# A change to a kernel

A Trainium2 kernel in raw Bass. Each change is traced through the code before it is run; then its result is given, and at the end why.

## The kernel

This version passes the check below. Parts that the changes do not touch are left out, as marked.

~~~python
from contextlib import ExitStack
import concourse.bass as bass
from concourse import mybir
F32 = mybir.dt.float32
BF16 = mybir.dt.bfloat16
I32 = mybir.dt.int32
ALU = mybir.AluOpType
ACT = mybir.ActivationFunctionType
AX = mybir.AxisListType
P = 128
T = 8192
NT = T // P
NB = 32
E = 8
C = 128
HID = 512
SL = 256
NX0 = 2 * T // SL + E - 1
NX1 = 2 * T // SL
CAP = 2048
QSLOT = [0, 0, 1, 1, 0, 2]
KSLOT = [0, 1, 0, 1, 2, 0]
NEG = -1.0e30
NH = NB * 16
KS = 12
NF = 3
MOE_AFTER = 9
def view(ap, off, dims):
    return bass.AP(tensor=ap.tensor, offset=ap.offset + off, ap=[list(ap.ap[0])] + [list(d) for d in dims])
def bcast(ap, axis, n):
    v = ap.unsqueeze(axis)
    shape = list(v.shape)
    shape[axis] = n
    return v.to_broadcast(shape)
class Order:
    def __init__(self, engine, sem):
        self.engine, self.sem, self.n = engine, sem, 0
    def mark(self, instruction):
        instruction.then_inc(self.sem, 1)
        self.n += 1
        return self.n
    def wait(self, n=None):
        self.engine.wait_ge(self.sem, self.n if n is None else n)
# ... lines 44 to 47 left out
def split_steps(n):
    b, h = n // 16, n % 16
    return [(b + 2, x, h - 3 * x) for x in range(4) if b + 2 < NB and 0 <= h - 3 * x <= 6]
def post_step(n):
    b, k = (n - 21) // 16, (n - 21) % 16
    return (b, k) if 0 <= b < NB and k < 12 else (None, None)
def stack_counts(b):
    before = range(b % 2, b + 1, 2)
    return (sum(192 if x > MOE_AFTER + 1 else 288 for x in before), sum(96 if x > MOE_AFTER + 1 else 0 for x in before))
def final_starts():
    starts, f = {}, 0
    for b in range(MOE_AFTER + 1, NB):
        for g in (0, 2):
            if f <= max(MOE_AFTER, b - 2):
                starts[f] = 8 * b + g
                f += 1
    for k in range(f, NB):
        starts[k] = 8 * NB + 2 + k - f
    return starts
FINAL = final_starts()
def final_steps(t):
    return [(f, t - FINAL[f]) for f in range(NB) if 1 <= t - FINAL[f] <= 6]
def barrier(e, s, upto):
    e.drain().then_inc(s.bar, 1)
    e.wait_ge(s.bar, upto)
def memory(nc, ctx, a, out):
    m = Mem()
    def sbx(stack, name, shape, dt=F32):
        return stack.enter_context(nc.sbuf_tensor("s_" + name, shape, dt))
    def sb(name, shape, dt=F32):
        return sbx(ctx, name, shape, dt)
    m.a = a
    m.PS = [ctx.enter_context(nc.psum_tensor(f"ps{k}", [P, 512], F32)) for k in range(8)]
    m.xd0 = nc.dram_tensor("xd0", (NX0 * SL, C), F32, kind="Internal").ap()
    m.yd0 = nc.dram_tensor("yd0", (NX0 * SL, C), F32, kind="Internal").ap()
    m.xd1 = nc.dram_tensor("xd1", (NX1 * SL + 2 * T, C), F32, kind="Internal").ap()
    m.yd1 = nc.dram_tensor("yd1", (NX1 * SL, C), F32, kind="Internal").ap()
    m.x1d = nc.dram_tensor("x1d", (T, C), F32, kind="Internal").ap().rearrange("(i p) c -> p i c", p=P)
# ... lines 86 to 99 left out
    m.scl = sb("scl", [P, 2])
# ... lines 101 to 112 left out
    def routing(stack, nm, mem=None):
        r = Mem()
        r.O = sbx(stack, nm + "O", [P, 2, NT, E])
        r.O2 = r.O[:].rearrange("p k i e -> p (k i) e")
        r.low = sbx(stack, nm + "low", [P, P])
        r.ones = sbx(stack, nm + "ones", [P, P])
        SA, TS = mem if mem else (sbx(stack, nm + x, [P, 2 * NT, E]) for x in ("SA", "TS"))
        r.SA, r.TS = SA[:, :, :], TS[:, :, :]
        r.pos = sbx(stack, nm + "pos", [P, 2 * NT])
        r.sf = sbx(stack, nm + "sf", [P, 2 * NT])
        r.base = sbx(stack, nm + "base", [P, 4, E])
        return r
# ... lines 125 to 136 left out
    m.r0.sc = m.SC
    fs.close()
    m.K6 = [[sb(f"K6{k}{h}", [P, 8, 512], BF16) for h in range(2)] for k in range(2)]
    m.PQ = [sb(f"PQ{k}", [P, 2, 3, 512], BF16) for k in range(2)]
    m.Q6 = [sb("Q60", [P, 8, 512], BF16)]
# ... lines 142 to 157 left out
    es.close()
    at = ExitStack()
    m.Q6.append(sbx(at, "Q61", [P, 8, 512], BF16))
    m.VM = [sbx(at, f"VM{k}", [P, 2 * 1024 + 64]) for k in range(2)]
    m.S1 = [sbx(at, f"S1{k}", [P, 384]) for k in range(5)]
    m.PP = [sbx(at, f"PP{k}", [P, 384]) for k in range(3)]
    m.YT = sbx(at, "YT", [P, 256])
    m.XB = sbx(at, "XB", [P, 2, C])
    m.YG = sbx(at, "YG", [P, 2, 2, C])
# ... lines 167 to 174 left out
    taken = [0]
    def from_rs(shape, dt=F32):
        n = shape[0] * (shape[1] if len(shape) == 2 else 1)
        w = n if dt == F32 else n // 2
        v = rs_words[:, taken[0]:taken[0] + w]
        taken[0] += w
        if dt != F32:
            v = v.bitcast(dt)
        return v.rearrange("p (a b) -> p a b", a=shape[0]) if len(shape) == 2 else v
    m.W1 = from_rs([3, P])
    m.OW = from_rs([2, P])
    m.OB = from_rs([C])
    m.BC = from_rs([64])
    m.MQ = from_rs([2, P], BF16)
    m.AUG = from_rs([16, P], BF16)
    m.MVt = [from_rs([256], BF16) for k in range(2)]
# ... lines 191 to 198 left out
    m.Q7 = [m.Q6[0][:].rearrange("p g n -> p (g n)")[:, 2048 * k:2048 * k + 2048].rearrange("p (g n) -> p g n", g=8)
            for k in range(2)]
    m.PR = [m.PQ[k][:].rearrange("p a b n -> p (a b n)")[:, 0:2304].rearrange("p (a n) -> p a n", a=3)
            for k in range(2)]
    bt = ExitStack()
    m.VN = [sbx(bt, f"VN{k}", [P, 4 * 2 * 576 + 64]) for k in range(2)]
    m.PX = [sbx(bt, f"PX{k}", [P, 512]) for k in range(3)]
    m.YC = sbx(bt, "YC", [P, 512])
    m.small1 = sbx(bt, "small1", [P, 2 * NT])
    m.mx = sbx(bt, "mx", [P, NT])
    m.r1 = routing(bt, "r1", [m.SS[:, 8 + 8 * k:16 + 8 * k, :].rearrange("p a (i e) -> p (a i) e", e=E) for k in range(2)])
    m.r1.sc = m.LG
    bt.close()
    xn_words = m.XN[:].rearrange("p i c -> p (i c)")
    def carver():
        used = [0]
        def carve(shape):
            n = 1
            for d in shape:
                n *= d
            v = xn_words[:, used[0]:used[0] + n]
            used[0] += n
            return v.rearrange("p (a b) -> p a b", a=shape[0]) if len(shape) == 2 else v
        return carve
# ... lines 223 to 239 left out
def semaphores(nc, ctx):
    s = Sems()
    def sem(name):
        return ctx.enter_context(nc.semaphore(name))
    s.bar = sem("barrier")
    s.v_seq, s.p_seq, s.a_seq = sem("v_seq"), sem("p_seq"), sem("a_seq")
    s.const, s.upb, s.sw, s.zero, s.w0, s.c1, s.bb = (sem("l_" + n) for n in ("const", "upb", "sw", "zero", "w0", "c1", "bb"))
# ... lines 247 to 260 left out
    s.vproj, s.vm, s.sc1, s.ev1, s.mask, s.sc2, s.prod, s.pv, s.yt = (sem(n) for n in (
        "vproj", "vm", "sc1", "ev1", "mask", "sc2", "prod", "pv", "yt"))
# ... lines 263 to 267 left out
    s.z1, s.kwin, s.vwin, s.kq, s.khi, s.kres, s.kmid, s.klo = (sem(n) for n in (
        "z1", "kwin", "vwin", "kq", "khi", "kres", "kmid", "klo"))
    s.su = [sem(f"l_su{k}") for k in range(2)]
    s.sq = [sem(f"l_sq{k}") for k in range(2)]
    s.scl_a, s.scl, s.val, s.vn, s.max, s.maxv, s.neg, s.mturn, s.mvt = (sem(n) for n in (
        "scl_a", "scl", "val", "vn", "max", "maxv", "neg", "mturn", "mvt"))
    s.sc, s.ex, s.wv, s.yc, s.rec, s.bc, s.yn, s.o1, s.given = (sem(n) for n in (
        "sc", "ex", "wv", "yc", "rec", "bc", "yn", "o1", "given"))
    s.zg = [sem(f"l_zg{k}") for k in range(NF)]
    s.zx = [sem(f"l_zx{k}") for k in range(NF)]
    s.out = [sem(f"l_out{k}") for k in range(NF)]
# ... lines 279 to 294 left out
def stack_queries(e, m, sem, b):
    k = b % 2
    for p_ in range(6):
        e.dma_start(m.Q7[k][16 * p_:16 * p_ + 16, :, :],
                    m.PR[k][:, QSLOT[p_]:QSLOT[p_] + 1, 0:256]).then_inc(sem, 16)
def stack_second(e, m, s, b):
# ... lines 301 to 305 left out
    else:
        e.wait_ge(s.sc, 8 * (b - 1))
    if b <= MOE_AFTER + 1:
        stack_queries(e, m, s.su[k], b)
# ... lines 310 to 313 left out
def expert_rows(e, m, s, x, n):
    X, Y = s.X[n], s.Y[n]
    def load(i):
        if i >= x.NXB:
            e.wait_ge(s.turn, x.base + i - x.NXB + 1)
        e.dma_start(x.X[i % x.NXB][:], x.xr[i]).then_inc(X[i % x.NXB], 16)
    def store(i):
        e.wait_ge(s.y, x.base + i + 1)
        e.dma_start(x.yr[i], x.Y[i % 2][:]).then_inc(Y[i % 2], 16)
# ... lines 323 to 332 left out
def sync_program(e, m, s):
# ... lines 334 to 338 left out
    e.dma_start(m.sbu[:], a["sb_up"].rearrange("(p j) -> p j", j=4)).then_inc(s.sw, 16)
    e.dma_start(m.sbd[:], a["sb_down"].partition_broadcast(P)).then_inc(s.sw, 16)
    e.wait_ge(s.zero_ready, 1)
    for k in range(8):
# ... lines 343 to 358 left out
    for n in range(NH + 20):
# ... lines 360 to 362 left out
        if n == 16 * 24:
            e.wait_ge(s.norm, 30)
            e.wait_ge(s.x1d[0], 16 * 11)
            e.wait_ge(s.x1d[1], 16 * 10)
            for d, src in ((m.W1, a["w1a"].rearrange("c (m n) -> c m n", m=3)),
                           (m.OW[0:64], a["o_w"].rearrange("(g p) n -> p g n", g=2)),
                           (m.OB, a["o_b"].partition_broadcast(P)), (m.BC, a["c_bc"]),
                           (m.MQ, a["c_mq"].bitcast(BF16).rearrange("p (h n) -> p h n", h=2)),
                           (m.AUG, a["c_aug"].bitcast(BF16).rearrange("p (h n) -> p h n", h=16)),
                           (m.MVt[0][0:64, :], a["c_mv"].bitcast(BF16)), (m.MVt[1][0:64, :], a["c_mv"].bitcast(BF16))):
                e.dma_start(d, src).then_inc(s.c1, 16)
        pb, k = post_step(n)
        if k == 4:
# ... lines 376 to 409 left out
def scatter_tile(e, m, xd, sem, i):
    for k in range(2):
        e.indirect_dma_start(out=xd, out_offset=bass.IndirectOffsetOnAxis(ap=m.slots[:, k, i:i + 1], axis=0),
                             in_=m.XN[:, i, :], in_offset=None).then_inc(sem, 16)
# ... lines 414 to 417 left out
    def load(i):
        k = i % x.NWB
        if i >= x.NWB:
            e.wait_ge(s.edown, i - x.NWB + 1)
        for h, src in ((0, up), (1, down)):
            e.indirect_dma_start(out=x.W[k][:, h, :], out_offset=None, in_=src,
                                 in_offset=bass.IndirectOffsetOnAxis(ap=m.idxw[:, i:i + 1], axis=0)).then_inc(s.W[0][k], 16)
        if i >= 5:
            e.wait_ge(s.y, i - 4)
        e.indirect_dma_start(out=m.DBt[i % 5][:], out_offset=None, in_=a["down_b"],
                             in_offset=bass.IndirectOffsetOnAxis(ap=m.idxb[:, i:i + 1], axis=0)).then_inc(s.W[0][k], 16)
# ... lines 429 to 432 left out
    src, dst = m.XT[:], m.XK.rearrange("p q n -> p (q n)")
# ... lines 434 to 444 left out
def gpsimd_program(e, m, s):
# ... lines 446 to 462 left out
    for n in range(NH + 20):
# ... lines 464 to 470 left out
        if n == 16 * 24:
# ... lines 472 to 474 left out
            for x in (m.XK, m.XV, m.MS[0][0], m.MS[0][1], m.MS[1][0], m.MS[1][1]):
                e.memset(x, 0.0).then_inc(s.z1, 1)
        if n < NH:
            for sb, x, k in split_steps(n):
# ... lines 479 to 486 left out
        pb, k = post_step(n)
# ... lines 488 to 501 left out
    barrier(e, s, 19)
    for k in range(2):
        e.memset(m.VN[k][:], 0.0).then_inc(s.z1, 1)
        e.wait_ge(s.z1, 7 + 2 * k)
        for q in range(8):
            i = e.memset(view(m.VN[k][:], q * 576 + 64, [[73, 8], [1, 1]]), 1.0)
        i.then_inc(s.z1, 1)
    for t in range(8 * NB + 12):
        b, g = t // 8, t % 8
        if g == 0 and MOE_AFTER + 1 <= b < NB - 1:
            e.wait_ge(s.kmid, b + 2)
            e.wait_ge(s.klo, b + 2)
            e.wait_ge(s.sc, 8 * b)
            stack_queries(e, m, s.sq[(b + 1) % 2], b + 1)
        if g < 2 and b + 3 < NB:
# ... lines 517 to 533 left out
def route_act(e, m, s, r, layer):
    for k in range(2):
        bank = m.PS[7 if layer == 0 else 6]
        e.wait_ge(s.cnt, 2 * layer + k + 1)
        e.wait_ge(s.wgt, layer + 1)
        e.copy(r.TS[:, k * NT:(k + 1) * NT, :].rearrange("p i e -> p (i e)"), bank[:]).then_inc(s.cnt_sb, 1)
        yield
def route_consts(e, m, s, r):
    e.dma_start(r.low[:], m.a["c_low"]).then_inc(s.const, 16)
    e.dma_start(r.ones[:], m.a["c_ones"]).then_inc(s.const, 16)
def split_act(e, m, s, i, k):
# ... lines 545 to 547 left out
    if k == 3:
        if b < 2:
            e.wait_ge(s.rq_v, i + 1)
        else:
            e.wait_ge(s.rq_p, i - 7)
            e.wait_ge(s.st[b % 2], 288 * (b // 2))
        e.copy(out, rq[:]).then_inc(s.hi, 1)
    if k == 5:
        if b >= 2 and x < 2:
            e.wait_ge(s.sub_p, 2 * (b - 2) + x + 1)
        else:
            e.wait_ge(s.sub_v, sub_v_count(i))
        e.copy(out, rq[:]).then_inc(s.mid, 1)
def sub_v_count(i):
    b, x = i // 4, i % 4
    return i + 1 if b < 2 else 8 + 2 * (b - 2) + x - 1
def value_copy(e, m, s, b):
    dst = view(m.VM[b % 2][:], 0, [[512, 4], [72, 8], [1, 8]])
    src = m.PS[6][:, 0:256].rearrange("p (g h d) -> p g h d", g=4, h=8)
    e.wait_ge(s.vproj, b + 1)
    e.wait_ge(s.zvm, 2)
    if b >= 2:
        e.wait_ge(s.pv, 16 * (b - 1))
    e.copy(dst, src).then_inc(s.vm, 1)
def value_windows(e, m, s, b, step):
    src, dst = m.XT[:], m.XV.rearrange("p q n -> p (q n)")
    if step == 0:
        e.wait_ge(s.z1, 6)
        e.wait_ge(s.xt, 17 + b)
        if b >= 1:
            e.wait_ge(s.val, b)
        e.copy(view(dst, 0, [[128, 4], [1, 64]]), view(src, b * 256, [[0, 4], [4, 64]]))
    for q in (0, 1) if step == 0 else (2, 3):
        lo, n = max(64 * q - 8, 0), 20 - 2 * (q in (0, 3))
        o = 128 * q + 64 + (6 if q == 0 else 0)
        i = e.copy(view(dst, o, [[3, n], [1, 3]]), view(src, b * 256 + lo + 1, [[4, n], [1, 3]]))
        if q == 3:
            i.then_inc(s.vwin, 1)
def split_second_act(e, m, s, b, step):
    k = b % 2
    if step == 0:
        e.wait_ge(s.kq, b + 1)
        if b < 2:
            e.wait_ge(s.st[k], 288 * (NB // 2))
        else:
            su, sq = stack_counts(b - 2)
            e.wait_ge(s.su[k], su)
            if sq:
                e.wait_ge(s.sq[k], sq)
        bank = m.PS[6 if b < 2 else 5]
        e.copy(m.PR[k][:, 0, 256:768], bank[:]).then_inc(s.khi, 1)
        e.copy(m.PR[k][:, 0, 0:256], m.PS[7][:, 0:256]).then_inc(s.khi, 1)
    if step == 2:
        e.wait_ge(s.kres, 2 * b + 2)
        e.copy(m.PR[k][:, 1, :], m.R1).then_inc(s.kmid, 1)
def value_pad(e, m, s, b):
    dst = view(m.VN[b % 2][:], 0, [[576, 8], [80, 8], [1, 8]])
    src = m.PS[6][:].rearrange("p (g h d) -> p g h d", g=8, h=8)
    e.wait_ge(s.val, b + 1)
    e.wait_ge(s.z1, 8 + 2 * (b % 2))
    if b >= 2:
        e.wait_ge(s.wv, 8 * (b - 1))
    e.copy(dst, src).then_inc(s.vn, 1)
def maximum_copy(e, m, s, b):
    e.wait_ge(s.mturn, b + 1)
    if b >= 2:
        e.wait_ge(s.sc, 8 * (b - 1))
    e.copy(m.MVt[b % 2][64:128, :], m.PS[7][64:128, 256:384].bitcast(BF16)).then_inc(s.mvt, 1)
def expert_act(e, m, s, x, n, func, bias):
    if n == 0:
# ... lines 618 to 620 left out
    def load(i):
        if n == 1 and i % 8 == 0:
            w = i // 8
            if w >= 2:
                e.wait_ge(s.edown, x.base + 8 * (w - 1))
            e.dma_start(x.W[w % 2][:, 0, :], m.a["w1"][w]).then_inc(s.W[1][w % 2], 16)
            e.dma_start(x.W[w % 2][:, 1, :], m.a["w2"][w].rearrange("(p j) n -> p (j n)", j=4)).then_inc(s.W[1][w % 2], 16)
# ... lines 628 to 636 left out
def scalar_program(e, m, s):
    a = m.a
    for dst, src in ((m.ident[:], a["c_ident"]), (m.small[:], a["c_small"]), (m.wgA[:, 0, :], a["g0"]),
                     (m.wgA[:, 1, :], a["g1"]), (m.bias8[:], a["bias"].partition_broadcast(P)),
                     (m.scl[:], a["us"].partition_broadcast(P))):
        e.dma_start(dst, src).then_inc(s.const, 16)
    e.wait_ge(s.const, 96)
    e.copy(m.identb[:], m.ident[:])
    e.dma_start(m.upb[:], a["up_b"].rearrange("e (p j) -> p e j", j=4)).then_inc(s.upb, 16)
    for g in range(16):
        e.wait_ge(s.xpose, g + 1)
        e.copy(m.XT[:, g * 512:g * 512 + 512], m.PS[g % 2][:]).then_inc(s.xt, 1)
    e.wait_ge(s.gate, 1)
    e.activation(m.SC[:], m.SC[:], ACT.Exp, scale=-1.0).then_inc(s.gate_exp, 1)
    e.wait_ge(s.sw, 64)
    for g in range(16):
# ... lines 653 to 671 left out
    for n in range(NH + 20):
        b, h = n // 16, n % 16
        if n < NH:
            e.wait_ge(s.sc1, n + 1)
            if n >= 5:
                e.wait_ge(s.prod, n - 4)
            e.mul(m.S1[n % 5][:], m.PS[n % 2][:, 0:384], 1.0 / 64.0).then_inc(s.ev1, 1)
        if 6 <= n < NH + 6 and (n - 6) % 16 == 15:
            yb = (n - 6) // 16
            e.wait_ge(s.pv, 16 * yb + 16)
            if yb >= 1:
                e.wait_ge(s.oproj, yb)
            e.copy(m.YT[:], m.PS[4][:, 0:256]).then_inc(s.yt, 1)
        pb, k = post_step(n)
        if k == 2:
            e.wait_ge(s.u, pb + 1)
            if pb >= 1:
                e.wait_ge(s.gated, pb)
            e.activation(m.EX[:], m.U[:], ACT.Tanh, scale=0.5).then_inc(s.tanh, 1)
        if k == 9:
            e.wait_ge(s.xpose, 17 + pb)
            e.copy(m.XT[:, pb * 256:pb * 256 + 256], m.PS[5][:, 256:512]).then_inc(s.xt, 1)
        if k == 11:
            e.wait_ge(s.lg1, pb + 1)
            e.copy(m.LG[:, 2 * pb:2 * pb + 2, :].rearrange("p c n -> p (c n)"), m.PS[5][:, 0:2 * E]).then_inc(s.lg_sb, 1)
        if n < NH:
            for sb, x, k in split_steps(n):
# ... lines 699 to 708 left out
    barrier(e, s, 19)
    e.activation(m.scl[:, 1:2], m.scl[:, 0:1], ACT.Exp, scale=-1.0).then_inc(s.scl_a, 1)
    value_pad(e, m, s, 0)
    gate = gate_act(e, m, s)
    e.wait_ge(s.scl, 1)
    for t in range(8 * NB + 12):
        b, g = t // 8, t % 8
        if b < NB:
            e.wait_ge(s.sc, t + 1)
            if t >= 3:
                e.wait_ge(s.wv, t - 2)
            e.activation(m.PX[t % 3][:], m.PS[2 + t % 2][:], ACT.Exp, scale=m.scl[:, 0:1]).then_inc(s.ex, 1)
            if b + 2 < NB and g in (0, 2) and b != MOE_AFTER + 1:
                split_second_act(e, m, s, b + 2, g)
            if b + 1 < NB and g < 2:
                value_windows(e, m, s, b + 1, g)
        for f, k in final_steps(t):
            if k == 5:
                e.wait_ge(s.fcomb, f + 1)
                if f >= NF:
                    e.wait_ge(s.fex, f - NF + 1)
                e.activation(m.ZE[f % NF], m.ZU[f % NF], ACT.Tanh, scale=0.5).then_inc(s.ftanh, 1)
        for _ in range(3):
            next(gate, None)
        if g == 7 and b < NB:
            if b + 1 < NB:
                value_pad(e, m, s, b + 1)
                maximum_copy(e, m, s, b + 1)
            e.wait_ge(s.wv, 8 * b + 8)
            if b >= 1:
                e.wait_ge(s.o1, b)
            e.copy(m.YC[0:72, :], m.PS[4][0:72, :]).then_inc(s.yc, 1)
        if t == 8 * (MOE_AFTER + 1) - 1:
            split_second_act(e, m, s, b + 3, 0)
            split_second_act(e, m, s, b + 3, 2)
# ... lines 744 to 746 left out
def gate_act(e, m, s):
    e.dma_start(m.small1[:], m.a["c_tok"]).then_inc(s.const, 16)
    yield
    e.wait_ge(s.gate, 2)
    e.activation(m.LG[:], m.LG[:], ACT.Exp).then_inc(s.gate_exp, 1)
    yield
    yield
    route_consts(e, m, s, m.r1)
    for _ in range(12):
        yield
    yield from route_act(e, m, s, m.r1, 1)
def route_dve(e, m, s, o, r, layer):
    O, O2, SA, TS, pos, sf, base = r.O, r.O2, r.SA, r.TS, r.pos, r.sf, r.base
    c1, s2 = SA[:, 0:NT, :], SA[:, NT:2 * NT, :]
# ... lines 761 to 805 left out
    src, dst, d = SA, TS, 1
# ... lines 807 to 810 left out
        src, dst, d = dst, src, 2 * d
        yield
    ex, inc = src, dst
# ... lines 814 to 816 left out
    bank = m.PS[7 if layer == 0 else 6]
# ... lines 818 to 887 left out
def gate_first(e, m, s, o):
    sc, base = m.SC, m.r0.base
# ... lines 890 to 911 left out
    UB = m.UB
# ... lines 913 to 926 left out
    mx, sc = m.mx, m.LG
# ... lines 928 to 940 left out
def statistics(e, m, s, o, i0, n, src, w6, tmp):
    done = [o.mark(e.bn_stats(w6[:, k, :], src[:, k, :])) for k in range(n)]
    for k in range(n):
        o.wait(done[k])
        last = e.bn_aggr(m.mv[:, i0 + k, :], w6[:, k, :])
    o.mark(last)
    o.wait()
    e.tensor_scalar(tmp[:, 0:n], m.mv[:, i0:i0 + n, 1], 1e-5, None, ALU.add).then_inc(s.var, 1)
def normalise(e, m, s, i0, n, src):
    for k in range(n):
        i = e.tensor_scalar(m.XN[:, i0 + k, :], src[:, k, :], m.mv[:, i0 + k, 0:1], m.rstd[:, i0 + k:i0 + k + 1],
                            ALU.subtract, ALU.mult)
    i.then_inc(s.norm, 1)
# ... lines 954 to 1017 left out
def split_second_dve(e, m, s, b, step):
    k = b % 2
    if step == 1:
        bank = m.PS[6 if b < 2 else 5]
        e.wait_ge(s.khi, 2 * b + 1)
        e.tensor_tensor(m.R1[:, 256:768], bank[:], m.PR[k][:, 0, 256:768], ALU.subtract).then_inc(s.kres, 1)
        e.wait_ge(s.khi, 2 * b + 2)
        e.tensor_tensor(m.R1[:, 0:256], m.PS[7][:, 0:256], m.PR[k][:, 0, 0:256], ALU.subtract).then_inc(s.kres, 1)
    if step == 3:
        e.wait_ge(s.kmid, b + 1)
        e.tensor_tensor(m.PR[k][:, 2, :], m.R1, m.PR[k][:, 1, :], ALU.subtract).then_inc(s.klo, 1)
def maxima_dve(e, m, s, b, k):
    hf, hq = k // 4, k % 4
    e.wait_ge(s.max, 8 * b + k + 1)
    e.tensor_reduce(m.MM[b % 2][:, hf, 4 * hq:4 * hq + 4], m.PS[k % 2][:].rearrange("p (x n) -> p x n", x=4),
                    AX.X, ALU.max).then_inc(s.maxv, 1)
def negate(e, m, s, o, b):
    k = b % 2
    MM, MR = m.MM[k], m.MR[k]
# ... lines 1037 to 1042 left out
        dst = [m.MS[k][hf][:, 64 + 16 * part:80 + 16 * part] for hf in range(2)]
# ... lines 1044 to 1053 left out
def second_post_dve(e, m, s, b, g):
    YC = m.YC
    if g == 1:
        e.wait_ge(s.yc, b + 1)
        e.reciprocal(YC[64:72, :], YC[64:72, :]).then_inc(s.rec, 1)
    if g == 5:
        e.wait_ge(s.bc, b + 1)
        e.tensor_tensor(YC[0:64, :], YC[0:64, :], m.PS[6][0:64, :], ALU.mult).then_inc(s.yn, 1)
    if g == 7:
        o = 2 * (b % KS)
        e.wait_ge(s.o1, b + 1)
        if b >= KS:
            e.wait_ge(s.taken, b - KS + 1)
        e.tensor_tensor(m.SS[:, o:o + 2, :], m.PS[6][:, 0:256].rearrange("p (c n) -> p c n", c=2), bcast(m.OB, 1, 2),
                        ALU.add).then_inc(s.given, 1)
def expert_dve(e, m, s, x, n, bias):
    if n == 1:
        e.wait_ge(s.bb, 32)
    def turned(i):
        e.wait_ge(s.turn, x.base + i + 1)
        if x.base + i >= 2:
            e.wait_ge(s.eup, 4 * (x.base + i - 1))
        e.tensor_copy(x.XG[i % 2][:], m.PS[6 + i % 2][:, 0:SL]).then_inc(s.xg, 1)
    def result(i):
        e.wait_ge(s.edown, x.base + i + 1)
        if n == 0:
            e.wait_ge(s.W[0][i % x.NWB], 48 * (i // x.NWB + 1))
        if i >= 2:
            e.wait_ge(s.Y[n][i % 2], 16 * (i // 2))
        e.tensor_tensor(x.Y[i % 2][:], m.PS[4 + i % 2][:, 0:SL].rearrange("p (t c) -> p t c", t=2),
                        bcast(bias(i), 1, 2), ALU.add).then_inc(s.y, 1)
# ... lines 1085 to 1091 left out
def vector_program(e, m, s):
    o = Order(e, s.v_seq)
    e.memset(m.pw[:], -0.5)
    def norm_statistics(k):
        e.wait_ge(s.x[k], 16)
        if k >= 2:
            e.wait_ge(s.rstd, k - 1)
        statistics(e, m, s, o, 8 * k, 8, m.XN[:, 8 * k:8 * k + 8, :], m.w6[k % 2], m.tmp[k % 2])
# ... lines 1100 to 1127 left out
    barrier(e, s, 14)
    e.memset(m.Q6[1][:], 0.0).then_inc(s.zq, 1)
    for n in range(NH + 20):
        b, h = n // 16, n % 16
        if 4 <= n < NH + 4:
            i = n - 4
            e.wait_ge(s.mask, i + 1)
            e.wait_ge(s.sc2, i + 1)
            if i >= 3:
                e.wait_ge(s.pv, i - 2)
            e.tensor_tensor(m.PP[i % 3][:], m.PS[2 + i % 2][:, 0:384], m.S1[i % 5][:], ALU.mult).then_inc(s.prod, 1)
        pb, pk = post_step(n)
        splits = split_steps(n) if n < NH else []
        for sb, x, k in splits:
# ... lines 1142 to 1159 left out
    o.wait()
    e.tensor_scalar(m.scl[:, 0:1], m.scl[:, 1:2], 8.0 ** -0.5, None, ALU.mult).then_inc(s.scl, 1)
    gate = gate_second(e, m, s, o)
    for t in range(8 * NB + 12):
# ... lines 1164 to 1173 left out
        for f, k in final_steps(t):
            z = f % NF
            U, ZG = m.ZU[z], m.ZG[z]
# ... lines 1177 to 1209 left out
def counts(e, m, s, r, layer, mat, sem, k):
    bank = m.PS[7 if layer == 0 else 6]
    e.wait_ge(s.onehot, layer + 1)
    e.wait_ge(s.const, (128, 176)[layer])
    e.matmul(bank[:], mat[:], r.O[:, k, :, :].rearrange("p i e -> p (i e)"), start=True, stop=True).then_inc(sem, 1)
# ... lines 1215 to 1217 left out
    pb = m.PS[6 + x % 2]
# ... lines 1219 to 1229 left out
def values_pe(e, m, s, b):
    if b == 0:
        e.wait_ge(s.rt, 7)
    elif b + 1 < NB:
        e.wait_ge(s.rt, 4 * (b + 1) + 3)
    else:
        e.wait_ge(s.vm, b)
    for c in range(2):
        i = e.matmul(m.PS[6][:, c * P:(c + 1) * P], m.XT[:, b * 256 + c * P:b * 256 + (c + 1) * P], m.W0[:, 8, :],
                     start=True, stop=True)
    i.then_inc(s.vproj, 1)
# ... lines 1241 to 1260 left out
        i.then_inc(s.lg1, 1)
def project(e, m, s, b):
    e.wait_ge(s.kwin, b + 1)
    e.wait_ge(s.c1, 128)
    if b == 0:
        e.wait_ge(s.vm, NB)
        e.wait_ge(s.rt, 4 * NB)
    else:
        e.wait_ge(s.kres, 2 * b)
    e.matmul(m.PS[6 if b < 2 else 5][:], m.W1[:, 1, :], m.XK.rearrange("p q n -> p (q n)"), start=True, stop=True)
    e.matmul(m.PS[7][:, 0:256], m.W1[:, 0, :], m.XT[:, b * 256:b * 256 + 256], start=True, stop=True).then_inc(s.kq, 1)
def values_second(e, m, s, b):
    e.wait_ge(s.vwin, b + 1)
    if b == 0:
        e.wait_ge(s.kres, 4)
    elif b == 1:
        e.wait_ge(s.cnt_sb, 4)
    else:
        e.wait_ge(s.given, b - 1)
    for q in range(4):
        i = e.matmul(m.PS[6][:, q * P:(q + 1) * P], m.XV[:, q, :], m.W1[:, 2, :], start=True, stop=True)
    i.then_inc(s.val, 1)
def stacked(e, s, b):
    su, sq = stack_counts(b)
    e.wait_ge(s.su[b % 2], su)
    if sq:
        e.wait_ge(s.sq[b % 2], sq)
def maxima_pe(e, m, s, b, k):
    x2, hf, hq = b % 2, k // 4, k % 4
    pb = m.PS[k % 2]
    stacked(e, s, b)
    e.wait_ge(s.c1, 128)
    if b == 0 and k < 2:
        e.wait_ge(s.ev1, NH)
    else:
        e.wait_ge(s.maxv, 8 * b + k - 1)
    e.matmul(pb[:], m.identb[:], bcast(m.MQ[:, hf, :], 1, 4), start=True, stop=False, skip_group_check=True)
    for x in range(4):
        h = 4 * hq + x
        for q2 in range(2):
            qb = 2 * hf + q2
            i = e.matmul(pb[64 * q2:64 * q2 + 64, x * P:(x + 1) * P], m.Q7[x2][:, h // 2, qb * 64:qb * 64 + 64],
                         m.K6[x2][h % 2][:, h // 2, qb * P:(qb + 1) * P], start=False, stop=(x == 3), skip_group_check=True)
    i.then_inc(s.max, 1)
def turn_max(e, m, s, b):
    e.wait_ge(s.neg, b + 1)
    if b >= 1:
        e.wait_ge(s.mvt, b)
    for hf in range(2):
        i = e.transpose(m.PS[7][:, 256 + hf * 64:256 + hf * 64 + 64].bitcast(BF16), m.MS[b % 2][hf], m.identb[:])
    i.then_inc(s.mturn, 1)
def second_scores(e, m, s, b, g):
    k, n, pb = b % 2, 8 * b + g, m.PS[2 + g % 2]
    stacked(e, s, b)
    e.wait_ge(s.mvt, b + 1)
    if n >= 2:
        e.wait_ge(s.ex, n - 1)
    for x in range(2):
        e.matmul(pb[:, x * 256:(x + 1) * 256], m.AUG[:, 2 * g + x, :], m.MVt[k], start=True, stop=False, skip_group_check=True)
        for qb in range(4):
            i = e.matmul(pb[:, x * 256 + qb * 64:x * 256 + qb * 64 + 64], m.K6[k][x][:, g, qb * P:(qb + 1) * P],
                         m.Q7[k][:, g, qb * 64:qb * 64 + 64], start=False, stop=True, skip_group_check=True)
    i.then_inc(s.sc, 1)
def weigh(e, m, s, b, g):
    n = 8 * b + g
    e.wait_ge(s.ex, n + 1)
    e.wait_ge(s.vn, b + 1)
    if b >= 1:
        e.wait_ge(s.yc, b)
    for x in range(2):
        G, hh = (2 * g + x) // 8, (2 * g + x) % 8
        for qb in range(4):
            o = qb * 1152 + G * 576 + hh * 72
            i = e.matmul(m.PS[4][0:72, G * 256 + qb * 64:G * 256 + qb * 64 + 64], m.VN[b % 2][:, o:o + 72],
                         m.PX[n % 3][:, x * 256 + qb * 64:x * 256 + qb * 64 + 64],
                         start=(hh == 0 and qb == 0), stop=(hh == 7), skip_group_check=True)
    i.then_inc(s.wv, 1)
def second_post_pe(e, m, s, b, g):
    if g == 4:
        e.wait_ge(s.rec, b + 1)
        e.wait_ge(s.vn, min(b + 2, NB))
        if b == 0:
            e.wait_ge(s.low_used, 4)
        e.matmul(m.PS[6][0:64, :], m.BC[64:72, :], m.YC[64:72, :], start=True, stop=True).then_inc(s.bc, 1)
    if g == 6:
        e.wait_ge(s.yn, b + 1)
        for c in range(2):
            for G in range(2):
                i = e.matmul(m.PS[6][:, c * P:(c + 1) * P], m.YC[0:64, G * 256 + c * P:G * 256 + (c + 1) * P],
                             m.OW[0:64, G, :], start=(G == 0), stop=(G == 1))
        i.then_inc(s.o1, 1)
def expert_pe(e, m, s, x, n):
    PS = m.PS
    def weights(i):
        if n == 0:
            e.wait_ge(s.W[0][i % x.NWB], 48 * (i // x.NWB + 1))
            return x.W[i % x.NWB]
        k = i // (CAP // SL)
        e.wait_ge(s.W[1][k % 2], 32 * (k // 2 + 1))
        return x.W[k % 2]
    def turn(i):
        e.wait_ge(s.X[n][i % x.NXB], 16 * (i // x.NXB + 1))
        if x.base + i >= 2:
            e.wait_ge(s.xg, x.base + i - 1)
        for t in range(2):
            ins = e.transpose(PS[6 + i % 2][:, t * P:(t + 1) * P], x.X[i % x.NXB][:, t, :], m.ident[:])
        ins.then_inc(s.turn, 1)
    def up(i):
        W = weights(i)
        e.wait_ge(s.xg, x.base + i + 1)
        for j in range(4):
            if x.base + i >= 1:
                e.wait_ge(s.eact, 4 * (x.base + i - 1) + j + 1)
            e.matmul(PS[j][:, 0:SL], view(W[:, 0, :], j, [[4, P]]), x.XG[i % 2][:], start=True, stop=True).then_inc(s.eup, 1)
    def down(i):
        W = weights(i)
        e.wait_ge(s.eact, 4 * (x.base + i) + 4)
        if x.base + i >= 2:
            e.wait_ge(s.y, x.base + i - 1)
        for c in range(2):
            for j in range(4):
                ins = e.matmul(PS[4 + i % 2][:, c * P:(c + 1) * P], x.HH[i % 2][:, j, c * P:(c + 1) * P],
                               W[:, 1, j * C:(j + 1) * C], start=(j == 0), stop=(j == 3))
        ins.then_inc(s.edown, 1)
    turn(0)
    for i in range(x.n):
        if i + 1 < x.n:
            turn(i + 1)
        up(i)
        if i >= 1:
            down(i - 1)
    down(x.n - 1)
def tensor_program(e, m, s):
    PS = m.PS
# ... lines 1395 to 1408 left out
    def shared_up(g):
        for j in range(4):
            if g >= 1:
                e.wait_ge(s.hact, 4 * (g - 1) + j + 1)
            e.matmul(PS[j][:], view(m.swu[:], j, [[4, P]]), m.XT[:, g * 512:(g + 1) * 512], start=True, stop=True).then_inc(s.sup, 1)
    def shared_down(g):
        pb = PS[4 + g % 2]
        e.wait_ge(s.hact, 4 * g + 4)
        if g >= 2:
            e.wait_ge(s.sout, g - 1)
        for c in range(4):
            for j in range(4):
                i = e.matmul(pb[:, c * P:(c + 1) * P], m.H[g % 2][:, j, c * P:(c + 1) * P], m.swd[:, j, :],
                             start=(j == 0), stop=(j == 3))
        i.then_inc(s.sdown, 1)
# ... lines 1424 to 1448 left out
    for n in range(NH + 20):
        b, h = n // 16, n % 16
        if n < NH:
            bank, K, Q, g = PS[n % 2], m.K6[b % 2][h % 2], m.Q6[b % 2], h // 2
            e.wait_ge(s.st[b % 2], 288 * (b // 2 + 1))
            if n >= 2:
                e.wait_ge(s.ev1, n - 1)
            e.matmul(bank[:, 0:256], K[:, g, 0:128], Q[:, g, 0:256], start=True, stop=True)
            e.matmul(bank[:, 256:384], K[:, g, 128:256], Q[:, g, 128:256], start=True, stop=True).then_inc(s.sc1, 1)
        if 4 <= n < NH + 4:
            i = n - 4
            ib, g = i // 16, (i % 16) // 2
            bank, K, Q = PS[2 + i % 2], m.K6[ib % 2][i % 2], m.Q6[ib % 2]
            if i >= 2:
                e.wait_ge(s.prod, i - 1)
            e.matmul(bank[:, 0:256], K[:, g, 256:384], Q[:, g, 256:512], start=True, stop=True)
            e.matmul(bank[:, 256:384], K[:, g, 384:512], Q[:, g, 384:512], start=True, stop=True).then_inc(s.sc2, 1)
        if 6 <= n < NH + 6:
            i = n - 6
            ib, ih = i // 16, i % 16
            G, hh = ih // 8, ih % 8
            o = PS[4][64 * G:64 * G + 64, :]
            v0 = G * 512 + hh * 64
            VM, PP = m.VM[ib % 2], m.PP[i % 3]
            e.wait_ge(s.prod, i + 1)
            e.wait_ge(s.vm, ib + 1)
            if ib >= 1:
                e.wait_ge(s.yt, ib)
            e.matmul(o[:, 0:256], VM[:, v0:v0 + 64], PP[:, 0:256], start=(hh == 0), stop=False, skip_group_check=True)
            e.matmul(o[:, 128:256], VM[:, 1024 + v0:1024 + v0 + 64], PP[:, 256:384], start=False, stop=(hh == 7),
                     skip_group_check=True).then_inc(s.pv, 1)
        if n == 499:
            project(e, m, s, 0)
        if n == 505:
# ... lines 1483 to 1485 left out
        pb, k = post_step(n)
# ... lines 1487 to 1498 left out
    for t in range(8 * NB + 8):
        b, g = t // 8, t % 8
        if b < NB:
            second_scores(e, m, s, b, g)
            if g >= 2:
                weigh(e, m, s, b, g - 2)
            if b + 1 < NB:
                for k in {4: (0, 1), 5: (2, 3, 4), 6: (5, 6, 7)}.get(g, ()):
                    maxima_pe(e, m, s, b + 1, k)
# ... lines 1508 to 1521 left out
                    e.wait_ge(s.low_used, 3)
                counts(e, m, s, m.r1, 1, m.r1.low, s.low, k)
        if g == 7 and b < NB:
            weigh(e, m, s, b, 6)
            if b + 3 < NB:
                project(e, m, s, b + 3)
            if b + 1 < NB:
                values_second(e, m, s, b + 1)
                turn_max(e, m, s, b + 1)
            weigh(e, m, s, b, 7)
        if t == 8 * (MOE_AFTER + 1) - 1:
            for k in (4, 6):
                second_post_pe(e, m, s, b, k)
            barrier(e, s, 24)
            expert_pe(e, m, s, m.x1, 1)
            barrier(e, s, 29)
def program(nc, a, out):
    with ExitStack() as ctx:
        m = memory(nc, ctx, a, out)
        s = semaphores(nc, ctx)
        sync_program(nc.sync, m, s)
        scalar_program(nc.scalar, m, s)
        vector_program(nc.vector, m, s)
        gpsimd_program(nc.gpsimd, m, s)
        tensor_program(nc.tensor, m, s)
def _bf16(x):
    import numpy as np
    u = np.ascontiguousarray(x, np.float32).view(np.uint32)
    return ((u + 0x7FFF + ((u >> 16) & 1)) >> 16).astype(np.uint16)
def _rounded(x):
    import numpy as np
    return (_bf16(x).astype(np.uint32) << 16).view(np.float32)
def _constants():
# ... lines 1555 to 1564 left out
    c["c_tok"] = np.tile(NX1 * SL + np.arange(2 * NT, dtype=f) * P, (P, 1)).astype(f)
# ... lines 1566 to 1572 left out
    cs[:, 0:256] = co.T[d % 4]
    cs[:, 256:] = si.T[d % 4] * np.where(d < 4, f(1), f(-1))[:, None]
    c["c_cs"] = cs
    bc = np.zeros((P, 64), f)
    for h in range(8):
        bc[64 + h, 8 * h:8 * h + 8] = 1
    c["c_bc"] = bc
    key = np.full((4, P), -10**6)
    for q in range(4):
        key[q, 0:64] = 4 * np.arange(64)
# ... lines 1583 to 1601 left out
def _order():
    return [(2 * (r % 8) + r // 64) * 8 + (r % 64) // 8 for r in range(P)]
def kernel(**inputs):
# ... lines 1605 to 1629 left out
    aps = {k[3:]: nc.dram_tensor(k, v.shape, mb.dt.from_np(v.dtype), kind="ExternalInput").ap() for k, v in arrays.items()}
    out = nc.dram_tensor("out_0", (T, C), mb.dt.float32, kind="ExternalOutput").ap()
# ... lines 1632 to 1635 left out
~~~

## The check

Each version is built for the chip and then run in the instruction-level simulator with its race detector on. The run must end, and the outputs must be finite and agree with the reference within bounds. A version can fail by a data race, a semaphore race, a deadlock, NaN or inf, wrong values, a read of memory that it has not written, or a refusal by the build. The simulator fills memory that was never written with NaN and refuses most reads of bytes that still belong to an earlier tile.

## Change 1, to the kernel above

~~~diff
--- before.py
+++ after.py
@@ -25,6 +25,8 @@
 KS = 12
 NF = 3
 MOE_AFTER = 9
+HEADS = [4 * (k % 4) + k // 4 for k in range(16)]
+PAIRS = [2 * (k % 4) + k // 4 for k in range(8)]
 def view(ap, off, dims):
     return bass.AP(tensor=ap.tensor, offset=ap.offset + off, ap=[list(ap.ap[0])] + [list(d) for d in dims])
 def bcast(ap, axis, n):
@@ -158,9 +160,9 @@
     es.close()
     at = ExitStack()
     m.Q6.append(sbx(at, "Q61", [P, 8, 512], BF16))
-    m.VM = [sbx(at, f"VM{k}", [P, 2 * 1024 + 64]) for k in range(2)]
+    m.VM = [sbx(at, f"VM{k}", [P, 2, 16, 32]) for k in range(2)]
     m.S1 = [sbx(at, f"S1{k}", [P, 384]) for k in range(5)]
-    m.PP = [sbx(at, f"PP{k}", [P, 384]) for k in range(3)]
+    m.PP = [sbx(at, f"PP{k}", [P, 384]) for k in range(8)]
     m.YT = sbx(at, "YT", [P, 256])
     m.XB = sbx(at, "XB", [P, 2, C])
     m.YG = sbx(at, "YG", [P, 2, 2, C])
@@ -182,9 +184,8 @@
             v = v.bitcast(dt)
         return v.rearrange("p (a b) -> p a b", a=shape[0]) if len(shape) == 2 else v
     m.W1 = from_rs([3, P])
-    m.OW = from_rs([2, P])
+    m.OW = from_rs([P])
     m.OB = from_rs([C])
-    m.BC = from_rs([64])
     m.MQ = from_rs([2, P], BF16)
     m.AUG = from_rs([16, P], BF16)
     m.MVt = [from_rs([256], BF16) for k in range(2)]
@@ -201,8 +202,9 @@
     m.PR = [m.PQ[k][:].rearrange("p a b n -> p (a b n)")[:, 0:2304].rearrange("p (a n) -> p a n", a=3)
             for k in range(2)]
     bt = ExitStack()
-    m.VN = [sbx(bt, f"VN{k}", [P, 4 * 2 * 576 + 64]) for k in range(2)]
-    m.PX = [sbx(bt, f"PX{k}", [P, 512]) for k in range(3)]
+    m.VN = [sbx(bt, f"VN{k}", [P, 4, 16, 32]) for k in range(2)]
+    m.ON = sbx(bt, "ON", [P, 4, 32])
+    m.PX = [sbx(bt, f"PX{k}", [P, 512]) for k in range(8)]
     m.YC = sbx(bt, "YC", [P, 512])
     m.small1 = sbx(bt, "small1", [P, 2 * NT])
     m.mx = sbx(bt, "mx", [P, NT])
@@ -271,8 +273,8 @@
     s.sq = [sem(f"l_sq{k}") for k in range(2)]
     s.scl_a, s.scl, s.val, s.vn, s.max, s.maxv, s.neg, s.mturn, s.mvt = (sem(n) for n in (
         "scl_a", "scl", "val", "vn", "max", "maxv", "neg", "mturn", "mvt"))
-    s.sc, s.ex, s.wv, s.yc, s.rec, s.bc, s.yn, s.o1, s.given = (sem(n) for n in (
-        "sc", "ex", "wv", "yc", "rec", "bc", "yn", "o1", "given"))
+    s.sc, s.ex, s.wv, s.yc, s.rec, s.yn, s.o1, s.given = (sem(n) for n in (
+        "sc", "ex", "wv", "yc", "rec", "yn", "o1", "given"))
     s.zg = [sem(f"l_zg{k}") for k in range(NF)]
     s.zx = [sem(f"l_zx{k}") for k in range(NF)]
     s.out = [sem(f"l_out{k}") for k in range(NF)]
@@ -365,8 +367,8 @@
             e.wait_ge(s.x1d[0], 16 * 11)
             e.wait_ge(s.x1d[1], 16 * 10)
             for d, src in ((m.W1, a["w1a"].rearrange("c (m n) -> c m n", m=3)),
-                           (m.OW[0:64], a["o_w"].rearrange("(g p) n -> p g n", g=2)),
-                           (m.OB, a["o_b"].partition_broadcast(P)), (m.BC, a["c_bc"]),
+                           (m.OW, a["o_w"]),
+                           (m.OB, a["o_b"].partition_broadcast(P)),
                            (m.MQ, a["c_mq"].bitcast(BF16).rearrange("p (h n) -> p h n", h=2)),
                            (m.AUG, a["c_aug"].bitcast(BF16).rearrange("p (h n) -> p h n", h=16)),
                            (m.MVt[0][0:64, :], a["c_mv"].bitcast(BF16)), (m.MVt[1][0:64, :], a["c_mv"].bitcast(BF16))):
@@ -502,10 +504,9 @@
     barrier(e, s, 19)
     for k in range(2):
         e.memset(m.VN[k][:], 0.0).then_inc(s.z1, 1)
-        e.wait_ge(s.z1, 7 + 2 * k)
-        for q in range(8):
-            i = e.memset(view(m.VN[k][:], q * 576 + 64, [[73, 8], [1, 1]]), 1.0)
-        i.then_inc(s.z1, 1)
+    e.memset(m.ON[:], 0.0).then_inc(s.z1, 1)
+    e.wait_ge(s.z1, 9)
+    e.memset(view(m.ON[:], 0, [[40, 4], [1, 8]]), 1.0).then_inc(s.z1, 1)
     for t in range(8 * NB + 12):
         b, g = t // 8, t % 8
         if g == 0 and MOE_AFTER + 1 <= b < NB - 1:
@@ -562,12 +563,12 @@
     b, x = i // 4, i % 4
     return i + 1 if b < 2 else 8 + 2 * (b - 2) + x - 1
 def value_copy(e, m, s, b):
-    dst = view(m.VM[b % 2][:], 0, [[512, 4], [72, 8], [1, 8]])
-    src = m.PS[6][:, 0:256].rearrange("p (g h d) -> p g h d", g=4, h=8)
+    dst = view(m.VM[b % 2][:], 0, [[128, 8], [40, 4], [1, 8]])
+    src = m.PS[6][:, 0:256].rearrange("p (g h d) -> p g h d", g=8, h=4)
     e.wait_ge(s.vproj, b + 1)
     e.wait_ge(s.zvm, 2)
     if b >= 2:
-        e.wait_ge(s.pv, 16 * (b - 1))
+        e.wait_ge(s.pv, 4 * (b - 1))
     e.copy(dst, src).then_inc(s.vm, 1)
 def value_windows(e, m, s, b, step):
     src, dst = m.XT[:], m.XV.rearrange("p q n -> p (q n)")
@@ -601,12 +602,12 @@
         e.wait_ge(s.kres, 2 * b + 2)
         e.copy(m.PR[k][:, 1, :], m.R1).then_inc(s.kmid, 1)
 def value_pad(e, m, s, b):
-    dst = view(m.VN[b % 2][:], 0, [[576, 8], [80, 8], [1, 8]])
-    src = m.PS[6][:].rearrange("p (g h d) -> p g h d", g=8, h=8)
+    dst = view(m.VN[b % 2][:], 0, [[128, 16], [40, 4], [1, 8]])
+    src = m.PS[6][:].rearrange("p (g h d) -> p g h d", g=16, h=4)
     e.wait_ge(s.val, b + 1)
-    e.wait_ge(s.z1, 8 + 2 * (b % 2))
+    e.wait_ge(s.z1, 8)
     if b >= 2:
-        e.wait_ge(s.wv, 8 * (b - 1))
+        e.wait_ge(s.wv, 2 * (b - 1))
     e.copy(dst, src).then_inc(s.vn, 1)
 def maximum_copy(e, m, s, b):
     e.wait_ge(s.mturn, b + 1)
@@ -678,7 +679,7 @@
             e.mul(m.S1[n % 5][:], m.PS[n % 2][:, 0:384], 1.0 / 64.0).then_inc(s.ev1, 1)
         if 6 <= n < NH + 6 and (n - 6) % 16 == 15:
             yb = (n - 6) // 16
-            e.wait_ge(s.pv, 16 * yb + 16)
+            e.wait_ge(s.pv, 4 * yb + 4)
             if yb >= 1:
                 e.wait_ge(s.oproj, yb)
             e.copy(m.YT[:], m.PS[4][:, 0:256]).then_inc(s.yt, 1)
@@ -715,9 +716,9 @@
         b, g = t // 8, t % 8
         if b < NB:
             e.wait_ge(s.sc, t + 1)
-            if t >= 3:
-                e.wait_ge(s.wv, t - 2)
-            e.activation(m.PX[t % 3][:], m.PS[2 + t % 2][:], ACT.Exp, scale=m.scl[:, 0:1]).then_inc(s.ex, 1)
+            if t >= 8:
+                e.wait_ge(s.wv, (t - 8) // 4 + 1)
+            e.activation(m.PX[t % 8][:], m.PS[2 + t % 2][:], ACT.Exp, scale=m.scl[:, 0:1]).then_inc(s.ex, 1)
             if b + 2 < NB and g in (0, 2) and b != MOE_AFTER + 1:
                 split_second_act(e, m, s, b + 2, g)
             if b + 1 < NB and g < 2:
@@ -734,10 +735,10 @@
             if b + 1 < NB:
                 value_pad(e, m, s, b + 1)
                 maximum_copy(e, m, s, b + 1)
-            e.wait_ge(s.wv, 8 * b + 8)
+            e.wait_ge(s.wv, 2 * b + 2)
             if b >= 1:
                 e.wait_ge(s.o1, b)
-            e.copy(m.YC[0:72, :], m.PS[4][0:72, :]).then_inc(s.yc, 1)
+            e.copy(m.YC[:], m.PS[4][:]).then_inc(s.yc, 1)
         if t == 8 * (MOE_AFTER + 1) - 1:
             split_second_act(e, m, s, b + 3, 0)
             split_second_act(e, m, s, b + 3, 2)
@@ -1055,10 +1056,10 @@
     YC = m.YC
     if g == 1:
         e.wait_ge(s.yc, b + 1)
-        e.reciprocal(YC[64:72, :], YC[64:72, :]).then_inc(s.rec, 1)
+        e.reciprocal(YC[:, 256:512], YC[:, 256:512]).then_inc(s.rec, 1)
     if g == 5:
-        e.wait_ge(s.bc, b + 1)
-        e.tensor_tensor(YC[0:64, :], YC[0:64, :], m.PS[6][0:64, :], ALU.mult).then_inc(s.yn, 1)
+        e.wait_ge(s.rec, b + 1)
+        e.tensor_tensor(YC[:, 0:256], YC[:, 0:256], YC[:, 256:512], ALU.mult).then_inc(s.yn, 1)
     if g == 7:
         o = 2 * (b % KS)
         e.wait_ge(s.o1, b + 1)
@@ -1133,9 +1134,9 @@
             i = n - 4
             e.wait_ge(s.mask, i + 1)
             e.wait_ge(s.sc2, i + 1)
-            if i >= 3:
-                e.wait_ge(s.pv, i - 2)
-            e.tensor_tensor(m.PP[i % 3][:], m.PS[2 + i % 2][:, 0:384], m.S1[i % 5][:], ALU.mult).then_inc(s.prod, 1)
+            if i >= 8:
+                e.wait_ge(s.pv, (i - 8) // 4 + 1)
+            e.tensor_tensor(m.PP[i % 8][:], m.PS[2 + i % 2][:, 0:384], m.S1[i % 5][:], ALU.mult).then_inc(s.prod, 1)
         pb, pk = post_step(n)
         splits = split_steps(n) if n < NH else []
         for sb, x, k in splits:
@@ -1310,44 +1311,43 @@
         i = e.transpose(m.PS[7][:, 256 + hf * 64:256 + hf * 64 + 64].bitcast(BF16), m.MS[b % 2][hf], m.identb[:])
     i.then_inc(s.mturn, 1)
 def second_scores(e, m, s, b, g):
-    k, n, pb = b % 2, 8 * b + g, m.PS[2 + g % 2]
+    k, n, pb, h2 = b % 2, 8 * b + g, m.PS[2 + g % 2], PAIRS[g]
     stacked(e, s, b)
     e.wait_ge(s.mvt, b + 1)
     if n >= 2:
         e.wait_ge(s.ex, n - 1)
     for x in range(2):
-        e.matmul(pb[:, x * 256:(x + 1) * 256], m.AUG[:, 2 * g + x, :], m.MVt[k], start=True, stop=False, skip_group_check=True)
+        e.matmul(pb[:, x * 256:(x + 1) * 256], m.AUG[:, 2 * h2 + x, :], m.MVt[k], start=True, stop=False, skip_group_check=True)
         for qb in range(4):
-            i = e.matmul(pb[:, x * 256 + qb * 64:x * 256 + qb * 64 + 64], m.K6[k][x][:, g, qb * P:(qb + 1) * P],
-                         m.Q7[k][:, g, qb * 64:qb * 64 + 64], start=False, stop=True, skip_group_check=True)
+            i = e.matmul(pb[:, x * 256 + qb * 64:x * 256 + qb * 64 + 64], m.K6[k][x][:, h2, qb * P:(qb + 1) * P],
+                         m.Q7[k][:, h2, qb * 64:qb * 64 + 64], start=False, stop=True, skip_group_check=True)
     i.then_inc(s.sc, 1)
-def weigh(e, m, s, b, g):
-    n = 8 * b + g
-    e.wait_ge(s.ex, n + 1)
+def weigh(e, m, s, b, r):
+    n, P4 = 8 * b + 4 * r, m.PS[4]
+    e.wait_ge(s.ex, n + 4)
     e.wait_ge(s.vn, b + 1)
+    e.wait_ge(s.z1, 10)
     if b >= 1:
         e.wait_ge(s.yc, b)
     for x in range(2):
-        G, hh = (2 * g + x) // 8, (2 * g + x) % 8
+        hh = 2 * r + x
         for qb in range(4):
-            o = qb * 1152 + G * 576 + hh * 72
-            i = e.matmul(m.PS[4][0:72, G * 256 + qb * 64:G * 256 + qb * 64 + 64], m.VN[b % 2][:, o:o + 72],
-                         m.PX[n % 3][:, x * 256 + qb * 64:x * 256 + qb * 64 + 64],
-                         start=(hh == 0 and qb == 0), stop=(hh == 7), skip_group_check=True)
+            for c in range(4):
+                e.matmul(P4[32 * c:32 * c + 32, qb * 64:qb * 64 + 64], m.VN[b % 2][:, qb, 4 * c + hh, :],
+                         m.PX[(n + c) % 8][:, x * 256 + qb * 64:x * 256 + qb * 64 + 64],
+                         start=(hh == 0 and qb == 0), stop=(hh == 3), skip_group_check=True)
+        for c in range(4):
+            i = e.matmul(P4[32 * c:32 * c + 32, 256:512], m.ON[:, hh, :], m.PX[(n + c) % 8][:, x * 256:x * 256 + 256],
+                         start=False, stop=(hh == 3), skip_group_check=True)
     i.then_inc(s.wv, 1)
 def second_post_pe(e, m, s, b, g):
-    if g == 4:
-        e.wait_ge(s.rec, b + 1)
+    if g == 6:
+        e.wait_ge(s.yn, b + 1)
         e.wait_ge(s.vn, min(b + 2, NB))
         if b == 0:
             e.wait_ge(s.low_used, 4)
-        e.matmul(m.PS[6][0:64, :], m.BC[64:72, :], m.YC[64:72, :], start=True, stop=True).then_inc(s.bc, 1)
-    if g == 6:
-        e.wait_ge(s.yn, b + 1)
         for c in range(2):
-            for G in range(2):
-                i = e.matmul(m.PS[6][:, c * P:(c + 1) * P], m.YC[0:64, G * 256 + c * P:G * 256 + (c + 1) * P],
-                             m.OW[0:64, G, :], start=(G == 0), stop=(G == 1))
+            i = e.matmul(m.PS[6][:, c * P:(c + 1) * P], m.YC[:, c * P:(c + 1) * P], m.OW, start=True, stop=True)
         i.then_inc(s.o1, 1)
 def expert_pe(e, m, s, x, n):
     PS = m.PS
@@ -1449,7 +1449,7 @@
     for n in range(NH + 20):
         b, h = n // 16, n % 16
         if n < NH:
-            bank, K, Q, g = PS[n % 2], m.K6[b % 2][h % 2], m.Q6[b % 2], h // 2
+            bank, K, Q, g = PS[n % 2], m.K6[b % 2][HEADS[h] % 2], m.Q6[b % 2], HEADS[h] // 2
             e.wait_ge(s.st[b % 2], 288 * (b // 2 + 1))
             if n >= 2:
                 e.wait_ge(s.ev1, n - 1)
@@ -1457,26 +1457,26 @@
             e.matmul(bank[:, 256:384], K[:, g, 128:256], Q[:, g, 128:256], start=True, stop=True).then_inc(s.sc1, 1)
         if 4 <= n < NH + 4:
             i = n - 4
-            ib, g = i // 16, (i % 16) // 2
-            bank, K, Q = PS[2 + i % 2], m.K6[ib % 2][i % 2], m.Q6[ib % 2]
+            ib, head = i // 16, HEADS[i % 16]
+            bank, K, Q, g = PS[2 + i % 2], m.K6[ib % 2][head % 2], m.Q6[ib % 2], head // 2
             if i >= 2:
                 e.wait_ge(s.prod, i - 1)
             e.matmul(bank[:, 0:256], K[:, g, 256:384], Q[:, g, 256:512], start=True, stop=True)
             e.matmul(bank[:, 256:384], K[:, g, 384:512], Q[:, g, 384:512], start=True, stop=True).then_inc(s.sc2, 1)
-        if 6 <= n < NH + 6:
-            i = n - 6
-            ib, ih = i // 16, i % 16
-            G, hh = ih // 8, ih % 8
-            o = PS[4][64 * G:64 * G + 64, :]
-            v0 = G * 512 + hh * 64
-            VM, PP = m.VM[ib % 2], m.PP[i % 3]
-            e.wait_ge(s.prod, i + 1)
+        if 6 <= n < NH + 6 and (n - 6) % 4 == 3:
+            i = n - 9
+            ib, hh = i // 16, (i % 16) // 4
+            VM = m.VM[ib % 2]
+            e.wait_ge(s.prod, i + 4)
             e.wait_ge(s.vm, ib + 1)
             if ib >= 1:
                 e.wait_ge(s.yt, ib)
-            e.matmul(o[:, 0:256], VM[:, v0:v0 + 64], PP[:, 0:256], start=(hh == 0), stop=False, skip_group_check=True)
-            e.matmul(o[:, 128:256], VM[:, 1024 + v0:1024 + v0 + 64], PP[:, 256:384], start=False, stop=(hh == 7),
-                     skip_group_check=True).then_inc(s.pv, 1)
+            for c in range(2):
+                for x in range(4):
+                    ins = e.matmul(PS[4][32 * x:32 * x + 32, 128 * c:256], VM[:, c, 4 * x + hh, :],
+                                   m.PP[(i + x) % 8][:, 256 * c:256 + 128 * c], start=(hh == 0 and c == 0),
+                                   stop=(hh == 3 and c == 1), skip_group_check=True)
+            ins.then_inc(s.pv, 1)
         if n == 499:
             project(e, m, s, 0)
         if n == 505:
@@ -1500,8 +1500,8 @@
         b, g = t // 8, t % 8
         if b < NB:
             second_scores(e, m, s, b, g)
-            if g >= 2:
-                weigh(e, m, s, b, g - 2)
+            if g == 5:
+                weigh(e, m, s, b, 0)
             if b + 1 < NB:
                 for k in {4: (0, 1), 5: (2, 3, 4), 6: (5, 6, 7)}.get(g, ()):
                     maxima_pe(e, m, s, b + 1, k)
@@ -1522,16 +1522,14 @@
                     e.wait_ge(s.low_used, 3)
                 counts(e, m, s, m.r1, 1, m.r1.low, s.low, k)
         if g == 7 and b < NB:
-            weigh(e, m, s, b, 6)
             if b + 3 < NB:
                 project(e, m, s, b + 3)
             if b + 1 < NB:
                 values_second(e, m, s, b + 1)
                 turn_max(e, m, s, b + 1)
-            weigh(e, m, s, b, 7)
+            weigh(e, m, s, b, 1)
         if t == 8 * (MOE_AFTER + 1) - 1:
-            for k in (4, 6):
-                second_post_pe(e, m, s, b, k)
+            second_post_pe(e, m, s, b, 6)
             barrier(e, s, 24)
             expert_pe(e, m, s, m.x1, 1)
             barrier(e, s, 29)
@@ -1573,10 +1571,6 @@
     cs[:, 0:256] = co.T[d % 4]
     cs[:, 256:] = si.T[d % 4] * np.where(d < 4, f(1), f(-1))[:, None]
     c["c_cs"] = cs
-    bc = np.zeros((P, 64), f)
-    for h in range(8):
-        bc[64 + h, 8 * h:8 * h + 8] = 1
-    c["c_bc"] = bc
     key = np.full((4, P), -10**6)
     for q in range(4):
         key[q, 0:64] = 4 * np.arange(64)
~~~

### Trace

1. The diff, in order.
 - `HEADS`, `PAIRS`: new orders for 16 heads and 8 pairs.
 - `m.VM` becomes [P,2,16,32] and `m.PP` goes from 3 to 8 slots. `m.OW` becomes [P], and `m.BC` goes.
 - `m.VN` becomes [P,4,16,32], `m.ON` [P,4,32] is new, and `m.PX` goes from 3 to 8 slots.
 - Semaphore `bc` goes. The DMA list on `s.c1` loses the `m.BC` entry and reshapes `m.OW`.
 - Pool memsets of `VN` and `ON` on `s.z1`.
 - `value_copy`, `value_pad`: new views and new `pv`, `wv`, `z1` counts.
 - `scalar_program`: new `pv` and `wv` counts; `YC` copied whole from `PS[4]`.
 - `second_post_dve`: reciprocal and multiply on `YC` alone.
 - `vector_program`: `PP` modulo 8.
 - `second_scores`, `weigh`, `second_post_pe`, and the tensor loops: four 32-row column tiles in `PS[4]`; `c_bc` removed.

2. Space. The `at` block: `VM` 16896 to 8192 bytes, `PP` 4608 to 12288, so 21504 becomes 20480. The `bt` block: `VN` 37376 to 16384, `PX` 6144 to 16384, `ON` 512, so 43520 becomes 33280. `from_rs` takes 192 fewer words. All of these shrink.

3. Layer 1 head mapping. Positions 4hh..4hh+3 give `HEADS` = 4x+hh. `value_copy` writes at g*128 + hh*40 with g = 4c+x, which is c*512 + (4x+hh)*32 + 8hh. The reader takes `VM[:, c, 4 * x + hh, :]`, so the output row is 32x+8hh+d = 8*head+d, the old row order. For c=0 the product slice is 0:256 into columns 0:256; for c=1 it is 256:384 into 128:256. The mapping agrees.

4. Do four starts in one bank clear each other's bits? `start=(hh == 0 and c == 0)` fires once per x, each on its own 32 partitions. The Trainium skill's PSUM page states that the clear covers the bank times the quadrants written, so quadrants are independent, and c=1 accumulates on columns already set. Output starts of 0/32/64/96 with M=32 are legal column tiles according to its TensorE page. All four use the full 128 rows, so there is no row-tile collision.

5. Layer 1 counts. The first PE trip is n=9, i=0: it waits `prod` >= 4. VectorE produces item 3 at its n=7 from `sc2`, which PE issued at n=7. At i=8 VectorE waits `pv` >= 1, the reader of slot 0; at i=12 it waits `pv` >= 2, the reader of slot 4. The batch end is n=21, i=12, giving `pv` 4, and ScalarE at n=21 waits 4. The next batch starts at n=25 and waits `yt` 1. The last trip is n=517, i=508. `value_copy` at b=2 waits `pv` 4. These counts close. The zeroing of `VM` and the `zvm` increments are in left-out lines.

6. Pool `z1`. Six earlier memsets give 6; `VN` gives 7 and 8; `ON` zero gives 9; `e.wait_ge(s.z1, 9)` orders the ones memset, which gives 10. `value_pad` needs 8 and `weigh` needs 10, all from one engine. `value_pad` writes qb*512 + (4c+hh)*32 + 8hh, which matches `VN[b % 2][:, qb, 4 * c + hh, :]`. Both `ON` writes precede the read through that 10.

7. Layer 2 `weigh`. `PAIRS[4r+c]` = 2c+r, so its x-th head is 4c+2r+x = 4c+hh. At b=0, r=0 (g=5) it waits `ex` 4; r=1 (g=7) waits `ex` 8. ScalarE at t=8 waits `wv` 1, at t=15 `wv` 2; both were issued in batch 0. In the last batch, t=255 waits `wv` 62, reached in batch 30. For each quadrant the first start clears columns 0:512, so the `ON` product with `start=False` overwrites columns 256:512 at hh=0 and adds later. Denominators land on the rows of their head.

8. `second_post_pe`, removed waits: `rec`, `vn`, `low_used`. `yn` follows `rec` on VectorE through `e.wait_ge(s.rec, b + 1)`; `vn` and `low_used` move to the g=6 block before it writes `PS[6]`. `YC` is rewritten only after `o1`. The unified `OW` rows match 8*head+d. The callers are partly left out. The printed order shows no conflict.

9. Removing `m.BC`: do the waits on `s.c1` still match its increments? The old list held W1, OW, OB, BC, MQ, AUG, MVt[0], MVt[1]: eight DMAs, each `then_inc(s.c1, 16)`, total 128. The new list holds W1, OW, OB, MQ, AUG, MVt[0], MVt[1]: seven, total 112. The waits are not in the diff: `project` keeps `e.wait_ge(s.c1, 128)` and `maxima_pe` keeps the same.

10. Could something else supply the missing 16? The printed code increments `s.c1` only in that loop, guarded by `if n == 16 * 24`, which is met once. The old sum was exactly 128, the threshold, so it needed no other source. Parts of the sync and gpsimd programs are left out, but no printed line adds to it. The DMA page states that each DMA's completion brings the full 16 and no more here, so the value ends at 112.

11. Consequence. TensorE at n=499 calls `project(e, m, s, 0)` and stops at `s.c1` >= 128 with 112. The rest of its queue never issues, including the `sc1` matmul of n=500, so ScalarE stops at its wait for `sc1` 501. VectorE follows on `sc2` and cannot reach barrier 19; Pool and sync then wait there too. This holds on every schedule.

12. Weighing. The head mapping, PSUM starts, slot reuse and `z1` counts close on printed lines; no earlier race, NaN or illegal operand was found. The certain fault is the unreduced `c1` threshold, met late in layer 1. The forecast is a run that hangs on `s.c1`.

Verdict before the run: it deadlocks (chance of passing: 4 in 100).

### Result

The version deadlocked.

~~~text
DeadlockException: Deadlock detected!
simulate(): machine quiescent with 7 timeline(s) still parked — deadlock:
  Core 0: PE is stuck at I-28524 (EventSemaphore, just before kernel.py:1271): l_c1 (Sem109) is 112 and must be >= 128. Everything found on this core that adds to it has run; SP I-1027 (DMACopy, kernel.py:375) is the last in program order.
  Core 0: ACT is stuck at I-5754 (EventSemaphore, just before kernel.py:599): kq (Sem210) is 0 and must be >= 1. PE I-28526 (Matmult, kernel.py:1272) would add 1, but comes 2 instructions after I-28524, where PE is stuck; 31 more instructions would add to it.
  Core 0: PL is stuck at I-19076 (TensorScalarAffineSelect, kernel.py:471): ev1 (Sem186) is 500 and must be >= 501. ACT I-5759 (Activation, kernel.py:679) would add 1, but comes 4 instructions after I-5754, where ACT is stuck; 11 more instructions would add to it.
  Core 0: SP is stuck at I-1212 (EventSemaphore, just before kernel.py:300): kmid (Sem213) is 0 and must be >= 1. ACT I-5767 (TensorCopy, kernel.py:603) would add 1, but comes 9 instructions after I-5754, where ACT is stuck; 31 more instructions would add to it.
  Core 0: DVE is stuck at I-13273 (EventSemaphore, just before kernel.py:1139): sc2 (Sem188) is 496 and must be >= 497. PE I-28533 (Matmult, kernel.py:1465) would add 1, but comes 7 instructions after I-28524, where PE is stuck; 15 more instructions would add to it.
~~~

## Trying a fix

Steps 9 to 11 found this fault: PE is parked in `project` on `l_c1`, 112 against 128, because seven DMAs remain. ACT's `kq`, PL's `ev1`, SP's `kmid` and DVE's `sc2` all follow from PE. Both printed waits, in `project` and `maxima_pe`, need 7 × 16 = 112.

~~~diff
--- before.py
+++ after.py
@@ -1263,5 +1263,5 @@
 def project(e, m, s, b):
     e.wait_ge(s.kwin, b + 1)
-    e.wait_ge(s.c1, 128)
+    e.wait_ge(s.c1, 112)
     if b == 0:
         e.wait_ge(s.vm, NB)
@@ -1291,5 +1291,5 @@
     pb = m.PS[k % 2]
     stacked(e, s, b)
-    e.wait_ge(s.c1, 128)
+    e.wait_ge(s.c1, 112)
     if b == 0 and k < 2:
         e.wait_ge(s.ev1, NH)
~~~

With 112, both waits still cover all seven loads, so no constant can be read early and `project` proceeds. Layer 2 then runs for the first time: the `wv` counts, the four quadrants of `PS[4]`, the `ON` sums and the `YC` order all agree on printed lines. A left-out wait on 128 or a left-out caller is the remaining risk; a pass is expected. Chance of passing: 87 in 100.

The patched version passed the check.

The run confirms that 112 at both waits ends the hang and that layer 2 then gives values within bounds; the patched version was not run on a chip. The patch cures the fault: 112 is the full sum of the seven loads, so no order is lost or added and the change stays whole. The `maxima_pe` hunk was not tested alone. The feared left-out wait on 128 did not stop the run.

## Why change 1 failed

A wait for at least a count is met only if the increments can sum to that count, and it guards every load only if it asks for their full sum. That is arithmetic in the code; the Trainium skill's DMA page adds that only the full 16 of each DMA marks its data as landed. Before the change, eight entries and the threshold 128 agreed. A chip would hang as well, since a wait above the total of all increments is never met (not run).

The trace in hindsight. The forecast was right, and by the real cause; steps 9 and 10 and the first sentence of step 11 decided it. The message settles step 10's doubt about left-out lines: everything found that adds to the semaphore has run.

Step 11 is wrong in its chain: "ScalarE stops at its wait for `sc1` 501" is false. ScalarE stopped earlier, in `split_second_act`, on `kq`. It is also false there that "Pool and sync then wait there too", meaning barrier 19: Pool stopped on `ev1` and SP on `kmid`. Those calls stand in left-out lines, so that part of the step was a guess. Step 8 rested partly on left-out callers; the patched version's pass bears out its conclusion.

To carry over. When a change removes a DMA from, or adds one to, a list whose entries all increment one semaphore, recount the total and compare it with every wait on that semaphore, including waits in functions that the diff does not touch.
